# A change to a kernel

A Trainium2 kernel in Tile. Each change is traced through the code before it is run; then its result is given, and at the end why.

## The inputs

From the reference program:

~~~python
kernel_name = 'mk_seq_preln_d1_jaxref_r4_7d0c1f'
~~~

The reference program's inputs, by name, type and shape:

~~~text
L0_attn_dense: float32 [4, 1024, 256]
L0_attn_adj_rows: int32 [32768]
L0_attn_adj_cols: int32 [32768]
L0_attn_adj_vals: float32 [32768]
L0_attn_wq: float32 [256, 64]
L0_attn_wk: float32 [256, 64]
L0_attn_wv_w: float32 [256, 256]
L0_attn_wv_b: float32 [256]
L0_attn_qkv_w: float32 [256, 1536]
L0_attn_out_w: float32 [512, 256]
L0_attn_out_b: float32 [256]
L0_attn_conv_w: float32 [8, 1, 33, 1]
L0_ffn_Wr: float32 [8, 256]
L0_ffn_W1: float32 [8, 1024, 256]
L0_ffn_W2: float32 [8, 256, 1024]
L0_ffn_W3: float32 [8, 1024, 256]
~~~

## The kernel

This version passes the check below. Parts that the changes do not touch are left out, as marked.

~~~python
from contextlib import ExitStack, nullcontext
import concourse.bass as bass
import concourse.tile as tile
from concourse import bass_isa, mybir
from concourse.masks import make_identity
from concourse._compat import with_exitstack
F32 = mybir.dt.float32
BF16 = mybir.dt.bfloat16
I32 = mybir.dt.int32
AF = mybir.ActivationFunctionType
ALU = mybir.AluOpType
AX = mybir.AxisListType
PSUM = bass.MemoryType.PSUM
DRAM = bass.MemoryType.DRAM
P = 128
B, N, D = 4, 1024, 256
NT = N // P
KD = D // P
H, DH, M = 8, 64, 64
NP = H // 2
# ... lines 21 to 23 left out
E = 32768
EC = E // P
CC = 88
EG = 8
DQ = 64
PL = 2
REST = 8
KB = 22
NX, FF = 8, 1024
NF = FF // P
NR = NX - 1
REG = B * N
NS = B * N // P + NR
# ... lines 37 to 42 left out
def tile_kernel(
# ... lines 44 to 52 left out
    wv_b: bass.AP,
    qkv_w: bass.AP,
    out_w: bass.AP,
    out_b: bass.AP,
    conv_rev: bass.AP,
    wr_t: bass.AP,
    w1_t: bass.AP,
    w2_t: bass.AP,
    w3_t: bass.AP,
    out: bass.AP,
):
    nc = tc.nc
    mm = nc.tensor.matmul
    def pool(name, bufs=1, **kw):
        return tc.tile_pool(name=name, bufs=bufs, **kw)
    const = ctx.enter_context(pool("const"))
    main = ctx.enter_context(pool("main", 8))
# ... lines 70 to 80 stand in the diff
    nc.gpsimd.memset(eps, EPS)
    ones = const.tile([P, P], F32, name="ones")
    nc.gpsimd.memset(ones, 1.0)
    iota_i = const.tile([P, P], I32, name="iota_i")
    nc.gpsimd.iota(iota_i, pattern=[[1, P]], base=0, channel_multiplier=0)
    iota = const.tile([P, P], F32, name="iota")
    nc.vector.tensor_copy(iota, iota_i)
    desc = const.tile([P, NX - 1], F32, name="desc")
    nc.vector.tensor_scalar(desc, iota[:, : NX - 1], -1.0, float(NX - 1), ALU.mult, ALU.add)
    identb = const.tile([P, P], BF16, name="identb")
    nc.vector.tensor_copy(identb, ident)
    def norm_stats(xt, t, what):
        mv = main.tile([P, B, 2], F32, tag="mv", name=f"mv{what}{t}", bufs=2)
        for b in range(B):
            st = main.tile([P, 6], F32, tag="st", name=f"st{what}{t}_{b}", bufs=4)
            nc.vector.bn_stats(st, xt[:, b, :])
            nc.vector.bn_aggr(mv[:, b, :], st)
        rstd = main.tile([P, B], F32, tag="rstd" + what, name=f"rstd{what}{t}")
        nmr = main.tile([P, B], F32, tag="nmr" + what, name=f"nmr{what}{t}")
        std = main.tile([P, B], F32, tag="std", name=f"std{what}{t}", bufs=2)
        nc.scalar.activation(std, mv[:, :, 1], AF.Sqrt, bias=eps)
        nc.vector.reciprocal(rstd, std)
        nc.vector.scalar_tensor_tensor(nmr, mv[:, :, 0], -1.0, rstd, ALU.mult, ALU.mult)
        return rstd, nmr
    def evac(i, dst, src, scale=None):
        if i % 2:
            if scale is None:
                nc.scalar.copy(dst, src)
            else:
                nc.scalar.activation(dst, src, AF.Copy, scale=scale)
        elif scale is None:
# ... lines 112 to 118 stand in the diff
    conv_d = dram.tile([H, P * (CW + 1)], F32, name="conv_d")
    edges_end = ctx.enter_context(ExitStack())
    ed = edges_end.enter_context(pool("edges"))
    row_lo = ed.tile([P, EC], BF16, name="row_lo")
# ... lines 123 to 128 stand in the diff
    qkT = ed.tile([P, N], F32, name="qkT")
    keys = [ed.tile([P, EC], F32, name=f"key{i}") for i in range(3)]
    packed = [ed.tile([P, CC], F32, name=f"packed{i}") for i in range(3)]
    cell = ed.tile([P, CC], I32, name="cell")
    pval = ed.tile([P, CC], F32, name="pval")
    most = ed.tile([P, 1], F32, name="most")
    over = ed.tile([P, 1], I32, name="over")
    one_lo = ed.tile([P, CC // 4, 32, 4], BF16, name="one_lo")
    one_hi = ed.tile([P, 32, CC], BF16, name="one_hi")
    def split3(dst, src, tmp):
        for i in range(3):
            nc.vector.tensor_copy(dst(i), src)
# ... lines 141 to 147 stand in the diff
        nc.vector.tensor_scalar(place, rows_i, P - 1, None, ALU.bitwise_and)
        nc.vector.tensor_copy(row_lo, place)
        nc.vector.tensor_scalar(place, rows_i, 7, None, ALU.arith_shift_right)
        nc.vector.tensor_copy(row_hi, place)
        nc.vector.tensor_scalar(rf, rows_i, 0.0, float(N - 1), ALU.max, ALU.min)
        nc.vector.tensor_tensor(rin, rf, rows_i, ALU.is_equal)
        cf, neg = wide("cf"), wide("neg")
        nc.vector.tensor_scalar(neg, vals, 0.0, None, ALU.not_equal)
        nc.vector.tensor_tensor(rin, rin, neg, ALU.mult)
        nc.vector.tensor_scalar(neg, cols_i, 0.0, float(N), ALU.is_lt, ALU.mult)
        nc.vector.tensor_tensor(cf, cols_i, neg, ALU.add)
        nc.vector.tensor_scalar(cf, cf, 0.0, float(N - 1), ALU.max, ALU.min)
        nc.vector.tensor_scalar(neg, cf, float(N - 1), None, ALU.is_equal)
        nc.vector.tensor_tensor(neg, neg, rin, ALU.mult)
        nc.vector.tensor_tensor(rin, rin, neg, ALU.subtract)
        n = et.tile([P, 1], F32, name="n")
# ... lines 164 to 171 stand in the diff
        for i, key in enumerate(keys):
            if i:
                bits = vals.bitcast(I32)
                if i == 1:
                    nc.vector.tensor_scalar(
                        what, bits, 16, 0xFFFF, ALU.arith_shift_right, ALU.bitwise_and
                    )
                else:
                    nc.vector.tensor_scalar(what, bits, 0xFFFF, None, ALU.bitwise_and)
            nc.vector.tensor_tensor(what, what, place, ALU.bitwise_or)
            nc.vector.tensor_tensor(key.bitcast(I32), what, mask, ALU.bitwise_and)
        nc.vector.tensor_tensor(neg, neg, vals, ALU.mult)
        split3(lambda i: last3[:, i], neg, neg)
# ... lines 185 to 188 left out
    def value(val, picked, b):
        _, b1, b2 = (s.bitcast(I32) for s in picked)
# ... lines 191 to 216 left out
    def edge_hots(et):
        lo, hi = et.tile([P, CC], BF16, name="lo5"), et.tile([P, CC], BF16, name="hi5")
        b = et.tile([P, CC], I32, name="hb")
        none = et.tile([P, CC], F32, name="hnone")
        b0 = packed[0].bitcast(I32)
        nc.vector.tensor_scalar(none, packed[0], 0.0, float(N * N), ALU.is_equal, ALU.mult)
        nc.vector.tensor_scalar(b, b0, 31, None, ALU.bitwise_and)
        nc.vector.tensor_tensor(lo, b, none, ALU.add)
        nc.vector.tensor_scalar(b, b0, 5, 31, ALU.logical_shift_right, ALU.bitwise_and)
        nc.vector.tensor_copy(hi, b)
        shape = [P, CC // 4, 32, 4]
        nc.vector.tensor_tensor(
            one_lo, lo.rearrange("p (g e) -> p g e", e=4).unsqueeze(2).to_broadcast(shape),
            iota_x[:, 0:32, 0:4].unsqueeze(1).to_broadcast(shape), ALU.is_equal,
        )
        shape = [P, 32, CC // 8, 8]
        nc.vector.tensor_tensor(
            one_hi.rearrange("p r (g e) -> p r g e", e=8),
            hi.rearrange("p (g e) -> p g e", e=8).unsqueeze(1).to_broadcast(shape),
            iota_x[:, 0:32, 0:8].unsqueeze(2).to_broadcast(shape), ALU.is_equal,
        )
    def edge_last(et, ps, gs):
        for g in gs:
            cs = slice(g * 16, g * 16 + 16)
            oh = et.tile([P, P, 16], BF16, tag="ohl", name=f"ohl{g}")
            nc.vector.tensor_tensor(
                oh, row_lo[:, cs].unsqueeze(1).to_broadcast([P, P, 16]), iota_x, ALU.is_equal
            )
            hi = et.tile([P, NT, 16], BF16, tag="hil", name=f"hil{g}")
            nc.vector.tensor_tensor(
                hi, row_hi[:, cs].unsqueeze(1).to_broadcast([P, NT, 16]), iota_x[:, 0:NT, :],
                ALU.is_equal,
            )
            rt = et.tile([P, 3, NT, 16], BF16, tag="rtl", name=f"rtl{g}")
            shape = [P, 3, NT, 16]
            nc.vector.tensor_tensor(
                rt, last3[:, :, cs].unsqueeze(2).to_broadcast(shape),
                hi.unsqueeze(1).to_broadcast(shape), ALU.mult,
            )
            pb = ps.tile([P, 512], F32, tag="ps", name=f"pl3_{g}")
            for i in range(16):
                mm(pb[:, 0 : 3 * NT], lhsT=oh[:, :, i],
                   rhs=rt[:, :, :, i].rearrange("p k h -> p (k h)"), start=(i == 0), stop=(i == 15))
            pbv = pb[:, 0 : 3 * NT].rearrange("p (k h) -> p h k", h=NT)
            if g:
                add = et.tile([P, NT], F32, tag="ladd", name=f"ladd{g}", bufs=2)
                nc.vector.tensor_reduce(add, pbv, AX.X, ALU.add)
                nc.vector.tensor_tensor(lastv, lastv, add, ALU.add)
            else:
                nc.vector.tensor_reduce(lastv, pbv, AX.X, ALU.add)
    iota_x = ed.tile([P, P, 16], BF16, name="iota_x")
    nc.vector.tensor_copy(iota_x, iota.unsqueeze(2).to_broadcast([P, P, 16]))
    with ExitStack() as at:
        wp = at.enter_context(pool("aw"))
# ... lines 271 to 307 stand in the diff
                nc.sync.dma_start(
# ... lines 309 to 324 stand in the diff
        nc.gpsimd.memset(near, 1.0)
        L = N // M
        nc.gpsimd.affine_select(
            out=near, in_=near, pattern=[[P, 4], [-L, 32]], compare_op=ALU.is_ge, fill=0.0,
            base=0, channel_multiplier=1,
        )
        nc.gpsimd.affine_select(
            out=near, in_=near, pattern=[[-P, 4], [L, 32]], compare_op=ALU.is_ge, fill=0.0,
            base=L - 1, channel_multiplier=-1,
        )
        jbd = ap.tile([P, P], F32, name="jbd", bufs=1)
        nc.gpsimd.memset(jbd, 0.0)
        nc.gpsimd.memset(jbd[0:64, 0:64], 1.0)
        nc.gpsimd.memset(jbd[64:128, 64:128], 1.0)
        qbd = ap.tile([P, NP, B, P], F32, name="qbd", bufs=1)
        kbd = ap.tile([P, NP, P], F32, name="kbd", bufs=1)
        xbd = wp.tile([P, NP, P], F32, name="xbd")
# ... lines 342 to 372 stand in the diff
        pT = ap.tile([P, KD, B, M], F32, name="pT", bufs=1)
        pt = ps.tile([P, KD, B, M], F32, tag="ps", name="ptl")
        for b in range(B):
            if b % 2:
                nc.scalar.activation(pl_x[:, b], pool_x[0:M, b], AF.Identity, bias=mean_l[:, b : b + 1])
            else:
                nc.vector.tensor_scalar(pl_x[:, b], pool_x[0:M, b], mean_l[:, b : b + 1], None, ALU.add)
# ... lines 380 to 386 stand in the diff
            for g in gs:
# ... lines 388 to 404 stand in the diff
            for i in range(2):
                f0 = i * H * DH + c * P
                for k in range(KD):
                    mm(pl[:, i, :], lhsT=wqk8[:, k, f0 : f0 + P],
                       rhs=pT[:, k].rearrange("p b m -> p (b m)"),
                       start=(k == 0), stop=(k == KD - 1))
            plv = pl.rearrange("p i (b m) -> p i b m", b=B)
            for j in range(2):
                r = slice(64 * j, 64 * j + 64)
                nc.vector.tensor_scalar_mul(qbd[r, c, :, r], plv[r, 0], DH ** -0.5 / L)
                nc.scalar.activation(kbd[r, c, r], plv[r, 1, 0], AF.Copy, scale=1.0 / L)
            nc.scalar.activation(klt[:, c], plv[:, 1], AF.Copy, scale=1.0 / L)
        a2 = ap.tile([P, B * NP, M], F32, name="a2", bufs=1)
        rsum = wp.tile([P, B * NP], F32, name="rsum")
        for h2 in range(2):
            pa2 = ps.tile([P, 8, M], F32, tag="ps", name=f"pa2_{h2}")
# ... lines 421 to 423 left out
            mx = ap.tile([P, 8], F32, tag="mx", name=f"mx2_{h2}")
            nc.vector.tensor_reduce(mx, pa2, AX.X, ALU.max)
            av = a2[:, h2 * 8 : h2 * 8 + 8, :]
            nc.vector.tensor_tensor(av, pa2, mx.unsqueeze(2).to_broadcast([P, 8, M]), ALU.subtract)
            nc.scalar.activation(av, av, AF.Exp)
            sm = ap.tile([P, 8], F32, tag="sm", name=f"sm2_{h2}")
# ... lines 430 to 437 left out
        for h2 in range(2):
# ... lines 439 to 449 left out
        g1 = hw.tile([P, KD, H * M], F32, name="g1")
        g3 = hw.tile([P, KD, H * M], F32, name="g3")
        for k in range(KD):
            for dst, wt, l, scale in ((g3, wT[1], qbd[:, :, 0, :], None), (g1, wT[0], kbd, DH ** -0.5)):
                pg = ps.tile([P, NP, P], F32, tag="ps", name="pg_lm")
# ... lines 455 to 460 left out
            pt = ps.tile([P, NP, P], F32, tag="ps", name=f"pto{k}")
# ... lines 462 to 465 left out
        pw = ps.tile([P, NP, P], F32, tag="ps", name="pwox")
# ... lines 467 to 471 left out
        pw = ps.tile([P, NP, P], F32, tag="ps", name="pbqk")
# ... lines 473 to 483 left out
        def prod(name, lhsT, rhs):
            pz = psz.tile([P, NP, P], F32, tag="pz", name=name)
# ... lines 486 to 491 left out
        pxt = psz.tile([P, NP, P], F32, tag="pz", name="pxt")
# ... lines 493 to 497 left out
        nc.scalar.activation(zT, xbd, AF.Copy, scale=isc)
        stt = nc.vector.scalar_tensor_tensor
        for it in range(PINV):
            psq = prod(f"psq{it}", za, za)
            zu = zt("zu", f"zu{it}")
            stt(zu, za, 7.0, psq, ALU.mult, ALU.subtract)
            if it < PINV - 1:
                sq = zt("sq", f"sq{it}")
                nc.scalar.activation(sq, psq, AF.Copy, scale=0.25)
                zy = zt("zy", f"zy{it}")
                stt(zy, za, 13.0 / 15.0, psq, ALU.mult, ALU.subtract)
                pza = prod(f"pza{it}", sq, zu)
                zn = zt("za", f"za_{it + 1}")
                stt(zn, zy, 3.75, pza, ALU.mult, ALU.add)
            zw = zt("zw", f"zw{it}")
            stt(zw, za, -15.0, id13.unsqueeze(1).to_broadcast([P, NP, P]), ALU.mult, ALU.add)
            nc.vector.tensor_tensor(zw, zw, prod(f"pzu{it}", za, zu), ALU.add)
# ... lines 515 to 520 stand in the diff
            for k in range(KD):
# ... lines 522 to 531 stand in the diff
                cs = slice(n2 * 512, n2 * 512 + 512)
                for k in range(KD):
                    mm(p3[:, cs], lhsT=g3[:, k, c * P : (c + 1) * P], rhs=d0T[:, k, cs],
                       start=(k == 0), stop=(k == KD - 1))
            mx3 = hp.tile([P, 1], F32, tag="mx3", name=f"mx3_{c}")
            nc.vector.tensor_reduce(mx3, p3, AX.X, ALU.max, negate=True)
            e3 = hp.tile([P, N], F32, tag="e3", name=f"e3_{c}", bufs=1)
# ... lines 539 to 551 stand in the diff
                   start=(s == 0), stop=(s == NT - 1))
# ... lines 553 to 580 stand in the diff
        zb = xbd
        nc.vector.tensor_copy(zb, pzb)
        inv.close()
        ep = at.enter_context(pool("edges2", 2))
        for n2 in range(2):
            lo, hi = n2 * 512, n2 * 512 + 512
            for c in range(NP):
                po = ps.tile([P, 512], F32, tag="ps", name=f"po{c}_{n2}")
                mm(po, lhsT=zb[:, c, :], rhs=a1T[:, c, lo:hi], start=True, stop=False)
                for j in range(2):
                    h = 2 * c + j
                    reach = []
                    for s in range(NT):
                        o0 = s * P - CK // 2
                        a, b = max(o0, lo), min(o0 + CW, hi)
                        if a < b:
                            reach.append((s, a, b, a - o0))
# ... lines 598 to 602 left out
        for n2 in range(2):
            cs = slice(n2 * 512, n2 * 512 + 512)
            pq = ps.tile([P, 512], F32, tag="ps", name=f"pqk{n2}")
            for k in range(KD):
                mm(pq, lhsT=wqk[:, k, :], rhs=d0T[:, k, cs], start=(k == 0), stop=False)
            for c in range(NP):
                mm(pq, lhsT=wox[:, c, :], rhs=a1T[:, c, cs], start=False, stop=(c == NP - 1))
            nc.scalar.activation(qkT[:, cs], pq, AF.Identity, bias=bqk)
        for n2 in range(2):
            ts = slice(n2 * 4, n2 * 4 + 4)
            pt = ps.tile([P, 4, P], F32, tag="ps", name=f"ptq{n2}")
            for i in range(4):
                s = n2 * 4 + i
                nc.tensor.transpose(pt[:, i, :], qkT[:, s * P : (s + 1) * P], ident)
            nc.scalar.copy(kn[:, ts], pt[:, :, DQ:])
            nc.vector.tensor_scalar_mul(qn[:, ts], pt[:, :, 0:DQ], 0.125)
        nc.sync.dma_start(out=k_d.rearrange("(t p) d -> p t d", p=P), in_=kn)
        pce = ps.tile([P, 512], F32, tag="ps", name="pce")
# ... lines 621 to 632 stand in the diff
        for h in range(4):
            mm(pn[:, 0:NT], lhsT=spread[:, h, :], rhs=edges[:, :, h], start=(h == 0), stop=False)
        onesb = wp.tile([P, 1], BF16, name="onesb")
        nc.vector.memset(onesb, 1.0)
        av = []
        for c in range(NT):
            av.append(late.tile([P, N], F32, tag="T", name=f"av{c}"))
            for i in range(PL):
                ac = ep.tile([P, N], F32, tag="ac", name=f"ac{c}_{i}") if i else av[c]
                nc.sync.dma_start(out=ac, in_=a_v[i][:, c])
                nz = ep.tile([P, NT, P], BF16, tag="nz", name=f"nz{c}_{i}")
                nc.vector.tensor_scalar(
                    nz.rearrange("p t r -> p (t r)"), ac, 0.0, None, ALU.not_equal
                )
                if i:
                    nc.vector.tensor_tensor(nz, nz, before, ALU.add)
                before = nz
                if i:
                    nc.vector.tensor_tensor(av[c], av[c], ac, ALU.add)
            for t in range(NT):
                mm(pn[:, t : t + 1], lhsT=nz[:, t, :], rhs=onesb,
                   start=False, stop=(c == NT - 1 and t == NT - 1))
# ... lines 655 to 677 stand in the diff
            col4.unsqueeze(2).to_broadcast([P, 4, 32]), ALU.mult,
        )
        lo_t = ep.tile([P, CC // 4, P], BF16, name="lo_t", bufs=1)
        for g in range(0, CC // 4, 8):
            n = min(8, CC // 4 - g)
            pt = ps.tile([P, 8, P], BF16, tag="ps", name=f"plo{g}")
            for i in range(n):
                nc.tensor.transpose(
                    pt[:, i, :], one_lo[:, g + i].rearrange("p l c -> p (l c)"), identb
                )
            nc.scalar.copy(lo_t[:, g : g + n, :], pt[:, 0:n, :])
        hit = ep.tile([P, CC], F32, name="hit", bufs=1)
        for g in range(0, CC, 16):
            n = min(16, CC - g)
            pk = ps.tile([P, 16, 32], F32, tag="ps", name=f"pk{g}")
# ... lines 693 to 696 left out
            hx = ep.tile([P, 16, 32], F32, tag="hx", name=f"hx{g}")
# ... lines 698 to 701 left out
            nc.vector.tensor_reduce(hit[:, g : g + n], hx[:, 0:n, :], AX.X, ALU.add)
        nbad = wp.tile([P, 1], F32, name="nbad")
        nc.vector.tensor_reduce(nbad, hit, AX.X, ALU.add)
        worst = wp.tile([P, 1], F32, name="worst")
        nc.gpsimd.partition_all_reduce(worst, nbad, P, bass_isa.ReduceOp.max)
        nc.vector.tensor_scalar(worst, worst, float(EG), 0.0, ALU.subtract, ALU.max)
        nc.vector.scalar_tensor_tensor(over, most, float(CC), worst, ALU.subtract, ALU.max)
        taken = ep.tile([P, CC], I32, name="taken", bufs=1)
        nc.vector.tensor_scalar(taken, hit, -1.0, None, ALU.mult)
# ... lines 711 to 716 stand in the diff
                mm(px, lhsT=a1T[:, c, t * P : (t + 1) * P], rhs=wo[:, c, :],
                   start=(c == 0), stop=(c == NP - 1))
            nc.vector.tensor_tensor(xg[:, t, :], px, outb, ALU.add)
    rc_ = ctx.enter_context(pool("r", side="right"))
    wpool = ctx.enter_context(pool("w", 2, side="right"))
    ph = ctx.enter_context(pool("ph", 4, space=PSUM))
    po_ = ctx.enter_context(pool("po", 2, space=PSUM))
    pm = ctx.enter_context(pool("pm", 2, space=PSUM))
    latest = [None]
# ... lines 726 to 746 left out
    nc.gpsimd.affine_select(
        out=low, in_=low, pattern=[[1, P]], compare_op=ALU.is_gt, fill=0.0,
        base=0, channel_multiplier=-1,
# ... lines 750 to 760 left out
            pt = pm.tile([P, B, P], F32, tag="pm", name=f"ptv{name}_{k}")
# ... lines 762 to 778 left out
    with ExitStack() as tl:
        sp = tl.enter_context(pool("s", 2))
        tok_i = sp.tile([P, NT * B], I32, name="tok_i", bufs=1)
        nc.gpsimd.iota(tok_i, pattern=[[P, NT], [N, B]], base=0, channel_multiplier=1)
        nc.vector.tensor_copy(tok, tok_i)
        own_i = sp.tile([P, 1], I32, name="own_i", bufs=1)
        nc.gpsimd.iota(own_i, pattern=[[1, 1]], base=0, channel_multiplier=1)
# ... lines 786 to 789 left out
        for rows in meta_d.rearrange("(q p c) w -> q p c w", q=8, p=P):
# ... lines 791 to 796 left out
        def direct(keys, name, acc, first, last):
            def some(what, dt=F32):
                return sp.tile([P, EG], dt, tag="d" + what, name=f"d{what}{name}")
# ... lines 800 to 816 left out
            shape = [P, EG, P]
            nc.vector.tensor_tensor(
                oh, lo.unsqueeze(2).to_broadcast(shape), iota.unsqueeze(1).to_broadcast(shape),
                ALU.is_equal,
            )
            hv = sp.tile([P, EG, NT], F32, tag="hv", name=f"hv{name}")
            shape = [P, EG, NT]
            nc.vector.tensor_tensor(
                hv, hi.unsqueeze(2).to_broadcast(shape),
                iota[:, 0:NT].unsqueeze(1).to_broadcast(shape), ALU.is_equal,
            )
            nc.vector.tensor_tensor(hv, hv, dv.unsqueeze(2).to_broadcast(shape), ALU.mult)
            for i in range(EG):
                kv = sp.tile([P, NT, DQ], F32, tag="kv", name=f"kv{name}_{i}")
                shape = [P, NT, DQ]
                nc.vector.tensor_tensor(
                    kv, hv[:, i, :].unsqueeze(2).to_broadcast(shape),
                    kg[:, i, :].unsqueeze(1).to_broadcast(shape), ALU.mult,
# ... lines 835 to 860 stand in the diff
        dot(term, pg)
        nc.vector.tensor_tensor(ar, ar, term, ALU.add)
        for t in range(2):
            rstd, nmr = stats[t]
            ln = sp.tile([P, B, D], F32, tag="ln", name=f"ln{t}", bufs=1)
            for b in range(B):
                nc.scalar.activation(
                    ln[:, b, :], x[t][:, b, :], AF.Identity, bias=nmr[:, b : b + 1],
                    scale=rstd[:, b : b + 1],
                )
            values(t, turned(sp, ln, f"e{t}"), ph, "ph")
        beyond = nc.values_load(over[0:1, 0:1], min_val=0, max_val=EC)
        with tc.If(beyond > 0):
            pg = ph.tile([P, NT, DQ], F32, tag="ph", name="pg_more")
            more = [packed] * (CC // EG - 1) + [keys] * ((EC - CC) // EG)
# ... lines 876 to 885 left out
        nc.scalar.activation(alpha, ar, AF.Exp, bias=amx, accum_out=asum)
        pt = pm.tile([P, 512], F32, tag="pm", name="ptot")
# ... lines 888 to 897 left out
    def place(t, sel, gate):
        seen = tp.tile([P, B + 1, NR], F32, tag="seen", name=f"seen{t}", bufs=2)
        pt = pm.tile([P, 512], F32, tag="pm", name=f"ppl{t}")
# ... lines 901 to 904 left out
        before = pt[:, 0:w].rearrange("p (b e) -> p b e", b=B)
# ... lines 906 to 930 left out
    def prologue(t):
        rstd, nmr = stats[t]
        xt = x[t]
# ... lines 934 to 965 left out
            pt = pm.tile([P, B, P], F32, tag="pm", name=f"pty{t}_{k}")
# ... lines 967 to 969 left out
        plg = pm.tile([P, 512], F32, tag="pm", name=f"plg{t}")[:, 0 : B * NX].rearrange(
            "p (b e) -> p b e", b=B
        )
# ... lines 973 to 980 left out
        mx, sm = small("gmx", 1), small("gsm", 1)
# ... lines 982 to 1002 left out
    def slots():
# ... lines 1004 to 1031 left out
        shape = [P, NS, NR]
# ... lines 1033 to 1042 left out
        pt = pm.tile([P, 512], F32, tag="pm", name="pmg")
# ... lines 1044 to 1050 left out
    def up(t, hs, fs):
        w1, w3, _ = w_all
        rhs = yT[t].rearrange("p k b n -> p k (b n)")
        for f in fs:
            pa = ph.tile([P, 512], F32, tag="ph", name=f"pa{t}_{f}")
            pb = ph.tile([P, 512], F32, tag="ph", name=f"pb{t}_{f}")
# ... lines 1057 to 1087 left out
        pt = pm.tile([P, KD, P], F32, tag="pm", name=f"pys{s}")
# ... lines 1089 to 1093 left out
    def slot_up(s, w, yst, half):
        w1, w3 = w
        fs = slice(half * 512, half * 512 + 512)
        pa = ph.tile([P, 512], F32, tag="ph", name=f"sa{s}_{half}")
        pb = ph.tile([P, 512], F32, tag="ph", name=f"sb{s}_{half}")
        for dst, wt in ((pa, w1), (pb, w3)):
# ... lines 1100 to 1107 left out
        pt = pm.tile([P, 512], F32, tag="pm", name=f"pht{s}_{half}")
# ... lines 1109 to 1129 left out
    for t in range(NT):
# ... lines 1131 to 1137 left out
        else:
            tab, ids, gate, full = slots()
            rows = {s: slot_rows(s, "ys", y_d) for s in range(3)}
# ... lines 1141 to 1193 left out
def kernel(**inputs):
# ... lines 1195 to 1219 left out
    for name, v in given.items():
        v = np.ascontiguousarray(v)
        arrays[f"in_{name}"] = v
        args.append(nc.dram_tensor(f"in_{name}", v.shape, mybir.dt.from_np(v.dtype), kind="ExternalInput").ap())
    args.append(nc.dram_tensor("out_0", (B, N, D), F32, kind="ExternalOutput").ap())
# ... lines 1225 to 1228 left out
~~~

## The check

Each version is built for the chip and then run in the instruction-level simulator with its race detector on. The run must end, and the outputs must be finite and agree with the reference within bounds. A version can fail by a data race, a semaphore race, a deadlock, NaN or inf, wrong values, a read of memory that it has not written, or a refusal by the build. The simulator fills memory that was never written with NaN and refuses most reads of bytes that still belong to an earlier tile. Tile gives a tile its slot at its first write; tiles of one tag take their slots in the order in which the code first writes them, while other ready work may be reordered; a deadlock over slots is found when the kernel is built. The race detector takes semaphore waits and drains, with what follows from them, as order. Queue order serves between TensorE's matmuls and transposes, except in the row-tile case below; on another engine it does not order a compute instruction's write after an earlier compute instruction's read, whatever the distance. It also counts as data races, when nothing orders them, two engines on one PSUM bank and 32-partition quadrant, reads included; two matmuls from different row tiles of one tiling mode into one bank and quadrant; and two Pool instructions in which different Q7 cores both read or both write the same 16 partitions, the cores being counted from each operand's start partition. A wait on an engine's compute instruction covers its earlier compute instructions. Most reads of SBUF or PSUM bytes last written under another tensor's name are refused, padding included.

## Change 1, to the kernel above

~~~diff
--- before.py
+++ after.py
@@ -70,11 +70,15 @@
     dram = ctx.enter_context(pool("dram", space=DRAM))
     dense_v = dense.rearrange("b (t p) d -> p t b d", p=P)
     out_v = out.rearrange("b (t p) d -> p t b d", p=P)
-    x = []
-    for t in range(NT):
-        xt = main.tile([P, B, D], F32, tag="x", name=f"x{t}")
-        nc.sync.dma_start(out=xt, in_=dense_v[:, t])
-        x.append(xt)
+    xa = const.tile([P, NT, B, D], F32, name="xa")
+    for b in range(B):
+        nc.sync.dma_start(out=xa[:, :, b, :], in_=dense_v[:, :, b, :])
+    x = [xa[:, t] for t in range(NT)]
+    heads, fresh = ExitStack(), ExitStack()
+    hw = heads.enter_context(pool("headsw", side="right"))
+    eb = fresh.enter_context(pool("edgesin", side="right"))
+    zero = eb.tile([P, N // 2], F32, name="zero")
+    nc.gpsimd.memset(zero, 0.0)
     ident = const.tile([P, P], F32, name="ident")
     make_identity(nc, ident)
     eps = const.tile([P, 1], F32, name="eps")
@@ -112,7 +116,7 @@
             nc.vector.tensor_copy(dst, src)
         else:
             nc.vector.tensor_scalar_mul(dst, src, scale)
-    stats, scattered = [], []
+    scattered = []
     xg = const.tile([P, NT, D], F32, name="xg")
     a_d = [dram.tile([N * N, 1], F32, name=f"a_d{i}") for i in range(PL)]
     k_d = dram.tile([N, DQ], F32, name="k_d")
@@ -123,6 +127,7 @@
     row_hi = ed.tile([P, EC], BF16, name="row_hi")
     last3 = ed.tile([P, 3, EC], BF16, name="last3")
     lastv = ed.tile([P, NT], F32, name="lastv")
+    ar = ed.tile([P, NT], F32, name="ar")
     good = ed.tile([P, NT], F32, name="good")
     qn = ed.tile([P, NT, DQ], F32, name="qn")
     kn = ed.tile([P, NT, DQ], F32, name="kn")
@@ -141,7 +146,7 @@
             if i < 2:
                 nc.vector.tensor_tensor(tmp, src, dst(i), ALU.subtract)
                 src = tmp
-    def edge_keys(et, rows_i, cols_i, vals):
+    def edge_keys(et, rows_i, cols_i, vals, slot):
         def wide(name, dt=F32):
             return et.tile([P, EC], dt, name=name, bufs=1)
         place, rf, rin = wide("place", I32), wide("rf"), wide("rin")
@@ -164,8 +169,7 @@
         nc.vector.tensor_reduce(n, rin, AX.X, ALU.add)
         nc.gpsimd.partition_all_reduce(most, n, P, bass_isa.ReduceOp.max)
         mask = cols_i
-        nc.gpsimd.iota(place, pattern=[[-1, EC]], base=EC - 1 + 64, channel_multiplier=0)
-        nc.vector.tensor_scalar(place, place, KB, None, ALU.logical_shift_left)
+        nc.vector.tensor_scalar(place, slot, KB, None, ALU.logical_shift_left)
         nc.vector.tensor_scalar(mask, rin, -1.0, None, ALU.mult)
         what = rows_i
         nc.vector.scalar_tensor_tensor(what, cf, float(N), rf, ALU.mult, ALU.add)
@@ -271,37 +275,18 @@
         ps = at.enter_context(pool("aps", 4, space=PSUM))
         psz = at.enter_context(pool("apz", 2, space=PSUM))
         psw = at.enter_context(pool("apw", 1, space=PSUM))
-        pre, heads, fresh = ExitStack(), ExitStack(), ExitStack()
+        pre = ExitStack()
         ap = pre.enter_context(pool("pre", 2))
-        hw = heads.enter_context(pool("headsw", side="right"))
-        eb = fresh.enter_context(pool("edgesin", side="right"))
         rows_i = eb.tile([P, EC], I32, name="rows_i")
         cols_i = eb.tile([P, EC], I32, name="cols_i")
         vals = eb.tile([P, EC], F32, name="vals")
         for dst, src in ((rows_i, adj_rows), (cols_i, adj_cols), (vals, adj_vals)):
             nc.scalar.dma_start(out=dst, in_=src.rearrange("(p c) -> p c", c=EC))
+        slot = eb.tile([P, EC], I32, name="slot")
+        nc.gpsimd.iota(slot, pattern=[[-1, EC]], base=EC - 1 + 64, channel_multiplier=0)
         qkv_v = qkv_w.rearrange("(k p) f -> p k f", p=P)
         wqk8 = ap.tile([P, KD, 2 * H * DH], F32, name="wqk8", bufs=1)
         nc.scalar.dma_start(out=wqk8, in_=qkv_v[:, :, 0 : 2 * H * DH])
-        wv8 = hw.tile([P, KD, H * DH], F32, name="wv8")
-        nc.scalar.dma_start(out=wv8, in_=qkv_v[:, :, 2 * H * DH :])
-        wo = wp.tile([P, NP, D], F32, name="wo")
-        nc.scalar.dma_start(out=wo, in_=out_w.rearrange("(c p) d -> p c d", p=P))
-        wqk = wp.tile([P, KD, P], F32, name="wqk")
-        nc.scalar.dma_start(out=wqk[:, :, 0:DQ], in_=wq.rearrange("(k p) d -> p k d", p=P))
-        nc.scalar.dma_start(out=wqk[:, :, DQ:], in_=wk.rearrange("(k p) d -> p k d", p=P))
-        outb = const.tile([P, D], F32, name="outb")
-        nc.scalar.dma_start(out=outb, in_=out_b.partition_broadcast(P))
-        outbT = wp.tile([P, KD], F32, name="outbT")
-        nc.scalar.dma_start(out=outbT, in_=out_b.rearrange("(k p) -> p k", p=P))
-        wv_sb = const.tile([P, KD, D], F32, name="wv_sb")
-        nc.scalar.dma_start(out=wv_sb, in_=wv_w.rearrange("(k p) d -> p k d", p=P))
-        wvb = const.tile([P, D], F32, name="wvb")
-        nc.scalar.dma_start(out=wvb, in_=wv_b.partition_broadcast(P))
-        wr_sb = const.tile([P, KD, NX], F32, name="wr_sb")
-        nc.scalar.dma_start(out=wr_sb, in_=wr_t.rearrange("(k p) e -> p k e", p=P))
-        zero = ap.tile([P, N // 2], F32, name="zero", bufs=1)
-        nc.gpsimd.memset(zero, 0.0)
         a_v = [a.rearrange("(c p r) o -> p c (r o)", p=P, r=N) for a in a_d]
         for a in a_v:
             for half in range(2):
@@ -309,16 +294,33 @@
                     out=a[:, :, half * 512 : half * 512 + 512],
                     in_=zero.unsqueeze(1).to_broadcast([P, NT, 512]),
                 )
-        nc.gpsimd.dma_start(
+        wv8 = hw.tile([P, KD, H * DH], F32, name="wv8")
+        nc.sync.dma_start(out=wv8, in_=qkv_v[:, :, 2 * H * DH :])
+        wo = wp.tile([P, NP, D], F32, name="wo")
+        nc.sync.dma_start(out=wo, in_=out_w.rearrange("(c p) d -> p c d", p=P))
+        wqk = wp.tile([P, KD, P], F32, name="wqk")
+        nc.sync.dma_start(out=wqk[:, :, 0:DQ], in_=wq.rearrange("(k p) d -> p k d", p=P))
+        nc.sync.dma_start(out=wqk[:, :, DQ:], in_=wk.rearrange("(k p) d -> p k d", p=P))
+        outb = const.tile([P, D], F32, name="outb")
+        nc.sync.dma_start(out=outb, in_=out_b.partition_broadcast(P))
+        outbT = wp.tile([P, KD], F32, name="outbT")
+        nc.sync.dma_start(out=outbT, in_=out_b.rearrange("(k p) -> p k", p=P))
+        wv_sb = const.tile([P, KD, D], F32, name="wv_sb")
+        nc.sync.dma_start(out=wv_sb, in_=wv_w.rearrange("(k p) d -> p k d", p=P))
+        wvb = const.tile([P, D], F32, name="wvb")
+        nc.sync.dma_start(out=wvb, in_=wv_b.partition_broadcast(P))
+        wr_sb = const.tile([P, KD, NX], F32, name="wr_sb")
+        nc.sync.dma_start(out=wr_sb, in_=wr_t.rearrange("(k p) e -> p k e", p=P))
+        nc.sync.dma_start(
             out=conv_d.rearrange("h (p x) -> p h x", x=CW + 1),
             in_=zero[:, 0 : CW + 1].unsqueeze(1).to_broadcast([P, H, CW + 1]),
         )
-        nc.gpsimd.dma_start(
+        nc.sync.dma_start(
             out=conv_d.rearrange("h (p x) -> p h x", x=CW + 1)[:, :, 0:CK],
             in_=conv_rev.unsqueeze(0).to_broadcast([P, H, CK]),
         )
         band = wp.tile([P, H, CW], F32, name="band")
-        nc.gpsimd.dma_start(
+        nc.sync.dma_start(
             out=band, in_=conv_d[:, 0 : P * CW].rearrange("h (p j) -> p h j", j=CW)
         )
         near = ap.tile([P, 4, 32], F32, name="near", bufs=1)
@@ -342,31 +344,61 @@
         bbd = wp.tile([P, NP, P], F32, name="bbd")
         for z in (qbd, kbd, xbd, bbd):
             nc.gpsimd.memset(z, 0.0)
+        wT = []
+        for i in range(2):
+            wt = ap.tile([P, NP, D], F32, name=f"wT{i}", bufs=1)
+            wT.append(wt)
+            for h2 in range(2):
+                pt = ps.tile([P, 2, D], F32, tag="ps", name=f"ptw{i}_{h2}")
+                for j in range(2):
+                    f0 = i * H * DH + (2 * h2 + j) * P
+                    for k in range(KD):
+                        nc.tensor.transpose(pt[:, j, k * P : (k + 1) * P], wqk8[:, k, f0 : f0 + P], ident)
+                nc.scalar.copy(wt[:, 2 * h2 : 2 * h2 + 2], pt)
+        lane_i = wp.tile([P, 1], I32, name="lane_i")
+        nc.gpsimd.iota(lane_i, pattern=[[1, 1]], base=0, channel_multiplier=1)
         d0T = wp.tile([P, KD, N], F32, name="d0T")
         pool_x = psw.tile([P, B, D], F32, tag="wide", name="pool_x")
         pool_m = psz.tile([P, NP, P], F32, tag="pz", name="pool_m")[:, 0, 0:B]
+        mva = ap.tile([P, B, NT, 2], F32, name="mva", bufs=1)
+        rstda = const.tile([P, NT, B], F32, name="rstda")
+        nmra = const.tile([P, NT, B], F32, name="nmra")
+        stats = [(rstda[:, t], nmra[:, t]) for t in range(NT)]
+        for b in range(B):
+            for t in range(NT):
+                st = main.tile([P, 6], F32, tag="st", name=f"sta{b}_{t}", bufs=4)
+                nc.vector.bn_stats(st, x[t][:, b, :])
+                nc.vector.bn_aggr(mva[:, b, t, :], st)
+            rstd, nmr = rstda[:, :, b], nmra[:, :, b]
+            std = main.tile([P, NT], F32, tag="stda", name=f"stda{b}", bufs=2)
+            nc.scalar.activation(std, mva[:, b, :, 1], AF.Sqrt, bias=eps)
+            nc.vector.reciprocal(rstd, std)
+            nc.vector.scalar_tensor_tensor(nmr, mva[:, b, :, 0], -1.0, rstd, ALU.mult, ALU.mult)
+            gw = ap.tile([P, 2, 4, 32], F32, tag="gw", name=f"gw{b}")
+            shape = [P, 2, 4, 32]
+            nc.gpsimd.tensor_tensor(
+                gw, near.unsqueeze(1).to_broadcast(shape),
+                rstd.rearrange("p (a i) -> p a i", i=4).unsqueeze(3).to_broadcast(shape), ALU.mult,
+            )
+            for t in range(NT):
+                a, i = divmod(t, 4)
+                mm(pool_x[32 * a : 32 * a + 32, b, :], lhsT=gw[:, a, i], rhs=x[t][:, b, :],
+                   start=(i == 0 and b % 2 == 0), stop=(i == 3 and b % 2 == 1))
+            for t in range(NT) if b == 0 else ():
+                d0 = ap.tile([P, D], F32, tag="d0", name=f"d0_{t}")
+                nc.scalar.activation(
+                    d0, x[t][:, 0, :], AF.Identity, bias=nmr[:, t : t + 1], scale=rstd[:, t : t + 1]
+                )
+                pt = ps.tile([P, 512], F32, tag="ps", name=f"ptr{t}")[:, 0 : KD * P].rearrange(
+                    "p (k n) -> p k n", k=KD
+                )
+                for k in range(KD):
+                    nc.tensor.transpose(pt[:, k, :], d0[:, k * P : (k + 1) * P], ident)
+                nc.scalar.copy(d0T[:, :, t * P : (t + 1) * P], pt)
         for t in range(NT):
-            rstd, nmr = norm_stats(x[t], t, "a")
-            stats.append((rstd, nmr))
-            i, rows = t % 4, slice(32 * (t // 4), 32 * (t // 4) + 32)
-            gw = ap.tile([P, B, 32], F32, tag="gw", name=f"gw{t}")
-            shape = [P, B, 32]
-            nc.vector.tensor_tensor(
-                gw, near[:, i].unsqueeze(1).to_broadcast(shape),
-                rstd.unsqueeze(2).to_broadcast(shape), ALU.mult,
-            )
-            for b in range(B):
-                mm(pool_x[rows, b, :], lhsT=gw[:, b, :], rhs=x[t][:, b, :],
-                   start=(i == 0 and b % 2 == 0), stop=(i == 3 and b % 2 == 1))
-            mm(pool_m[rows], lhsT=near[:, i], rhs=nmr, start=(i == 0), stop=(i == 3))
-            d0 = ap.tile([P, D], F32, tag="d0", name=f"d0_{t}")
-            nc.scalar.activation(d0, x[t][:, 0, :], AF.Identity, bias=nmr[:, 0:1], scale=rstd[:, 0:1])
-            pt = ps.tile([P, 512], F32, tag="ps", name=f"ptr{t}")[:, 0 : KD * P].rearrange(
-                "p (k n) -> p k n", k=KD
-            )
-            for k in range(KD):
-                nc.tensor.transpose(pt[:, k, :], d0[:, k * P : (k + 1) * P], ident)
-            nc.scalar.copy(d0T[:, :, t * P : (t + 1) * P], pt)
+            a, i = divmod(t, 4)
+            mm(pool_m[32 * a : 32 * a + 32], lhsT=near[:, i], rhs=nmra[:, t, :],
+               start=(i == 0), stop=(i == 3))
         mean_l = ap.tile([M, B], F32, name="mean_l", bufs=1)
         nc.vector.tensor_copy(mean_l, pool_m[0:M])
         pl_x = ap.tile([M, B, D], F32, name="pl_x", bufs=1)
@@ -380,7 +412,7 @@
             for k in range(KD):
                 nc.tensor.transpose(pt[:, k, b, :], pl_x[:, b, k * P : (k + 1) * P], ident[0:M, 0:M])
         nc.vector.tensor_copy(pT, pt)
-        edge_keys(eb, rows_i, cols_i, vals)
+        edge_keys(eb, rows_i, cols_i, vals, slot)
         fresh.close()
         hp = heads.enter_context(pool("heads", 2, side="right"))
         def picks(gs):
@@ -388,17 +420,6 @@
                 pick(keys, [s[:, g * 8 : g * 8 + 8] for s in packed])
             edge_pack(ed, slice(gs.start * 8, gs.stop * 8))
         picks(range(0, 2))
-        wT = []
-        for i in range(2):
-            wt = ap.tile([P, NP, D], F32, name=f"wT{i}", bufs=1)
-            wT.append(wt)
-            for h2 in range(2):
-                pt = ps.tile([P, 2, D], F32, tag="ps", name=f"ptw{i}_{h2}")
-                for j in range(2):
-                    f0 = i * H * DH + (2 * h2 + j) * P
-                    for k in range(KD):
-                        nc.tensor.transpose(pt[:, j, k * P : (k + 1) * P], wqk8[:, k, f0 : f0 + P], ident)
-                nc.scalar.copy(wt[:, 2 * h2 : 2 * h2 + 2], pt)
         klt = ap.tile([P, NP, B, M], F32, name="klt", bufs=1)
         for c in range(NP):
             pl = ps.tile([P, 2, B * M], F32, tag="ps", name=f"pl{c}")
@@ -515,6 +536,21 @@
             zTn = zt("zT", f"zT_{it + 1}")
             nc.scalar.activation(zTn, prod(f"pzT{it}", zw, zT), AF.Copy, scale=0.25)
             za, zT = zn, zTn
+        spread = wp.tile([32, 4, P], F32, name="spread")
+        nc.vector.memset(spread, 0.0)
+        for h in range(4):
+            nc.vector.tensor_scalar(
+                spread[:, h, 32 * h : 32 * h + 32], ident[0:32, 0:32], -1.0, None, ALU.mult
+            )
+        nc.vector.tensor_scalar(lane_i, lane_i, 3, None, ALU.bitwise_and)
+        lane = wp.tile([P, 1], F32, name="lane")
+        nc.vector.tensor_copy(lane, lane_i)
+        col4 = wp.tile([P, 4], F32, name="col4")
+        nc.vector.tensor_scalar(col4, iota[:, 0:4], lane, None, ALU.is_equal)
+        fan = wp.tile([P, 4, 32, 4], BF16, name="fan")
+        nc.vector.tensor_copy(
+            fan, ident.rearrange("p (h l) -> p h l", l=32).unsqueeze(3).to_broadcast([P, 4, 32, 4])
+        )
         v = wp.tile([P, NT, H * DH], F32, name="v")
         for s in range(NT):
             pv = ps.tile([P, 512], F32, tag="ps", name=f"pv{s}")
@@ -522,10 +558,34 @@
                 mm(pv, lhsT=d0T[:, k, s * P : (s + 1) * P], rhs=wv8[:, k, :],
                    start=(k == 0), stop=(k == KD - 1))
             evac(s, v[:, s, :], pv)
-        picks(range(2, 5))
-        picks(range(5, 8))
-        picks(range(8, CC // 8))
         edge_hots(ed)
+        a1T = ap.tile([P, NP, N], F32, name="a1T", bufs=1)
+        p1 = {}
+        def score(s):
+            p1[s] = psz.tile([P, H, M], F32, tag="pz", name=f"p1_{s}")
+            for k in range(KD):
+                mm(p1[s].rearrange("p h m -> p (h m)"), lhsT=d0T[:, k, s * P : (s + 1) * P],
+                   rhs=g1[:, k, :], start=(k == 0), stop=(k == KD - 1))
+        def soft(s):
+            mx = hp.tile([P, H], F32, tag="mx", name=f"mx1_{s}")
+            nc.vector.tensor_reduce(mx, p1[s], AX.X, ALU.max, negate=True)
+            a1 = hp.tile([P, H, M], F32, tag="a1", name=f"a1_{s}")
+            sm = hp.tile([P, H], F32, tag="sm", name=f"sm1_{s}")
+            for h in range(H):
+                nc.scalar.activation(a1[:, h, :], p1[s][:, h, :], AF.Exp, bias=mx[:, h : h + 1],
+                                     accum_out=sm[:, h : h + 1])
+            nc.vector.reciprocal(sm, sm)
+            nc.vector.tensor_tensor(a1, a1, sm.unsqueeze(2).to_broadcast([P, H, M]), ALU.mult)
+            if s + 1 < NT:
+                score(s + 1)
+            pt = ps.tile([P, NP, P], F32, tag="ps", name=f"pt1_{s}")
+            for c in range(NP):
+                nc.tensor.transpose(
+                    pt[:, c, :], a1[:, 2 * c : 2 * c + 2, :].rearrange("p j m -> p (j m)"), ident
+                )
+            evac(1, a1T[:, :, s * P : (s + 1) * P], pt)
+        todo = [range(2, 4), range(4, 6), range(6, 8), range(8, CC // 8)]
+        score(0)
         for c in range(NP):
             p3 = psw.tile([P, N], F32, tag="wide", name=f"p3_{c}")
             for n2 in range(2):
@@ -539,13 +599,17 @@
             s3 = hp.tile([P, 1], F32, tag="s3", name=f"s3_{c}")
             nc.scalar.activation(e3, p3, AF.Exp, bias=mx3, accum_out=s3)
             nc.vector.reciprocal(s3, s3)
+            soft(2 * c)
+            edge_last(hp, ps, range(4 * c, 4 * c + 2))
             e3T = hp.tile([P, NT, P], F32, tag="e3T", name=f"e3T{c}", bufs=1)
             for n2 in range(2):
                 pt = ps.tile([P, 4, P], F32, tag="ps", name=f"pt3_{c}_{n2}")
                 for i in range(4):
                     s = n2 * 4 + i
                     nc.tensor.transpose(pt[:, i, :], e3[:, s * P : (s + 1) * P], ident)
-                evac(n2, e3T[:, n2 * 4 : n2 * 4 + 4, :], pt)
+                evac(1, e3T[:, n2 * 4 : n2 * 4 + 4, :], pt)
+            soft(2 * c + 1)
+            edge_last(hp, ps, range(4 * c + 2, 4 * c + 4))
             pb = ps.tile([P, P], F32, tag="ps", name=f"pb{c}")
             for s in range(NT):
                 mm(pb, lhsT=e3T[:, s, :], rhs=v[:, s, c * P : (c + 1) * P],
@@ -553,28 +617,7 @@
             for j in range(2):
                 r = slice(64 * j, 64 * j + 64)
                 nc.vector.tensor_scalar(bbd[r, c, r], pb[r, r], s3[r, :], None, ALU.mult)
-        a1T = ap.tile([P, NP, N], F32, name="a1T", bufs=1)
-        for s in range(NT):
-            p1 = ps.tile([P, H, M], F32, tag="ps", name=f"p1_{s}")
-            for k in range(KD):
-                mm(p1.rearrange("p h m -> p (h m)"), lhsT=d0T[:, k, s * P : (s + 1) * P],
-                   rhs=g1[:, k, :], start=(k == 0), stop=(k == KD - 1))
-            mx = hp.tile([P, H], F32, tag="mx", name=f"mx1_{s}")
-            nc.vector.tensor_reduce(mx, p1, AX.X, ALU.max)
-            a1 = hp.tile([P, H, M], F32, tag="a1", name=f"a1_{s}")
-            nc.vector.tensor_tensor(a1, p1, mx.unsqueeze(2).to_broadcast([P, H, M]), ALU.subtract)
-            nc.scalar.activation(a1, a1, AF.Exp)
-            sm = hp.tile([P, H], F32, tag="sm", name=f"sm1_{s}")
-            nc.vector.tensor_reduce(sm, a1, AX.X, ALU.add)
-            nc.vector.reciprocal(sm, sm)
-            nc.vector.tensor_tensor(a1, a1, sm.unsqueeze(2).to_broadcast([P, H, M]), ALU.mult)
-            pt = ps.tile([P, NP, P], F32, tag="ps", name=f"pt1_{s}")
-            for c in range(NP):
-                nc.tensor.transpose(
-                    pt[:, c, :], a1[:, 2 * c : 2 * c + 2, :].rearrange("p j m -> p (j m)"), ident
-                )
-            evac(1, a1T[:, :, s * P : (s + 1) * P], pt)
-            edge_last(hp, ps, range(2 * s, 2 * s + 2))
+            picks(todo[c])
         heads.close()
         late = ctx.enter_context(pool("late", 8, side="right"))
         pzb = prod("pzb", zT, bbd)
@@ -621,12 +664,6 @@
         for i in range(CC):
             mm(pce[0:32, 0:32], lhsT=one_lo[:, i // 4, :, i % 4], rhs=one_hi[:, :, i],
                start=(i == 0), stop=(i == CC - 1))
-        spread = ep.tile([32, 4, P], F32, name="spread", bufs=1)
-        nc.gpsimd.memset(spread, 0.0)
-        for h in range(4):
-            nc.vector.tensor_scalar(
-                spread[:, h, 32 * h : 32 * h + 32], ident[0:32, 0:32], -1.0, None, ALU.mult
-            )
         edges = wp.tile([32, NT, 4], F32, name="edges")
         nc.vector.tensor_copy(edges.rearrange("p t h -> p (t h)"), pce[0:32, 0:32])
         pn = ps.tile([P, 512], F32, tag="ps", name="pn")
@@ -655,23 +692,12 @@
         nc.vector.tensor_scalar(good, pn[:, 0:NT], -0.5, None, ALU.is_gt)
         bad = wp.tile([P, NT], BF16, name="bad")
         nc.vector.tensor_scalar(bad, pn[:, 0:NT], -0.5, None, ALU.is_lt)
-        fan = ep.tile([P, 4, 32, 4], BF16, name="fan", bufs=1)
-        nc.vector.tensor_copy(
-            fan, ident.rearrange("p (h l) -> p h l", l=32).unsqueeze(3).to_broadcast([P, 4, 32, 4])
-        )
         ptab = ps.tile([P, 512], F32, tag="ps", name="ptab")[:, 0:32].rearrange(
             "p (t h) -> p t h", h=4
         )
         for h in range(4):
             mm(ptab[:, :, h], lhsT=fan[:, h].rearrange("p l c -> p (l c)"), rhs=bad,
                start=(h == 0), stop=(h == 3))
-        lane_i = wp.tile([P, 1], I32, name="lane_i")
-        nc.gpsimd.iota(lane_i, pattern=[[1, 1]], base=0, channel_multiplier=1)
-        nc.vector.tensor_scalar(lane_i, lane_i, 3, None, ALU.bitwise_and)
-        lane = wp.tile([P, 1], F32, name="lane")
-        nc.vector.tensor_copy(lane, lane_i)
-        col4 = wp.tile([P, 4], F32, name="col4")
-        nc.vector.tensor_scalar(col4, iota[:, 0:4], lane, None, ALU.is_equal)
         table = ep.tile([P, 4, 32], BF16, name="table", bufs=1)
         nc.vector.tensor_tensor(
             table, ptab.rearrange("p t h -> p (t h)").unsqueeze(1).to_broadcast([P, 4, 32]),
@@ -711,6 +737,18 @@
         for s3 in packed:
             b = s3.bitcast(I32)
             nc.vector.tensor_tensor(b, b, taken, ALU.bitwise_and)
+        gq = ep.tile([DQ, N], F32, name="gq", bufs=1)
+        for n2 in range(2):
+            pg = ps.tile([P, 512], F32, tag="ps", name=f"pg{n2}")
+            cs = slice(n2 * 512, n2 * 512 + 512)
+            for c in range(NT):
+                mm(pg[0:DQ, :], lhsT=kn[:, c, :], rhs=av[c][:, cs], start=(c == 0), stop=(c == NT - 1))
+            nc.vector.scalar_tensor_tensor(gq[:, cs], pg[0:DQ, :], 0.125, qkT[0:DQ, cs], ALU.mult, ALU.mult)
+        pa = ps.tile([P, 512], F32, tag="ps", name="par")
+        for t in range(NT):
+            mm(pa[:, t : t + 1], lhsT=gq[:, t * P : (t + 1) * P], rhs=ones[0:DQ, 0:1],
+               start=(t == 0), stop=(t == NT - 1))
+        nc.vector.tensor_tensor(ar, pa[:, 0:NT], good, ALU.mult)
         for t in range(NT):
             px = ps.tile([P, D], F32, tag="ps", name=f"px{t}")
             for c in range(NP):
@@ -835,26 +873,13 @@
                 )
                 mm(acc, lhsT=oh[:, i, :], rhs=kv,
                    start=(first and i == 0), stop=(last and i == EG - 1))
-        ar = sp.tile([P, NT], F32, name="ar", bufs=1)
         term = sp.tile([P, NT], F32, name="term", bufs=1)
         lastk = sp.tile([P, P], F32, name="lastk", bufs=1)
         nc.vector.tensor_copy(lastk, ident[:, P - 1 : P].to_broadcast([P, P]))
-        gq = sp.tile([DQ, N], F32, name="gq", bufs=1)
-        for n2 in range(2):
-            pg = ph.tile([P, 512], F32, tag="ph", name=f"pg{n2}")
-            cs = slice(n2 * 512, n2 * 512 + 512)
-            for c in range(NT):
-                mm(pg[0:DQ, :], lhsT=kn[:, c, :], rhs=av[c][:, cs], start=(c == 0), stop=(c == NT - 1))
-            nc.vector.scalar_tensor_tensor(gq[:, cs], pg[0:DQ, :], 0.125, qkT[0:DQ, cs], ALU.mult, ALU.mult)
-        pa = pm.tile([P, 512], F32, tag="pm", name="par")
-        for t in range(NT):
-            mm(pa[:, t : t + 1], lhsT=gq[:, t * P : (t + 1) * P], rhs=ones[0:DQ, 0:1],
-               start=(t == 0), stop=(t == NT - 1))
         pk = pm.tile([P, 512], F32, tag="pm", name="pkl")
         mm(pk[:, 0:DQ], lhsT=lastk, rhs=kn[:, NT - 1, :], start=True, stop=True)
         dot(term, pk[:, 0:DQ].unsqueeze(1).to_broadcast([P, NT, DQ]))
         nc.vector.tensor_tensor(lastv, lastv, term, ALU.mult)
-        nc.vector.tensor_tensor(ar, pa[:, 0:NT], good, ALU.mult)
         nc.vector.tensor_tensor(ar, ar, lastv, ALU.add)
         pg = ph.tile([P, NT, DQ], F32, tag="ph", name="pg_bad")
         direct(packed, "", pg, True, True)
~~~

### Trace

**Step 1. Inventory, in diff order.**
- x: eight `main` tiles become one `const` tile `xa` [128, 8, 4, 256], loaded by four DMAs. `hw` and `eb` open earlier; `zero` moves to `eb`.
- `stats` list removed here; `ar` is added to `ed`.
- `edge_keys` takes `slot` and shifts it into `place`.
- Weight, conv and band DMAs move to sync; the iota goes into `slot`.
- `wT` transposes and the `lane_i` iota move up; statistics run b-outer into `mva`, `rstda`, `nmra`; `gw` is computed on gpsimd; `pool_x`, `pool_m` matmuls are reordered.
- `spread`, `lane`, `col4`, `fan` move into `wp`, ahead of `v`.
- The three `picks` calls before `edge_hots(ed)` are deleted. `score`/`soft` use `psz` tag "pz". The c loop interleaves `soft`, `edge_last`, and `picks(todo[c])` at its end.
- `gq`, `par`, `ar` move into the attention block.

**Step 2. xa and its views.** Size per partition is 8·4·256·4 = 32768 bytes, equal to eight slots of 4096. DMA b writes `xa[:, :, b, :]`, dim 0 being partitions and the source `dense_v[:, :, b, :]` having the same [128, 8, 256] shape. `x[t][:, b, :]` reads a region that load b wrote. All 32 (t, b) blocks are covered by b = 0..3.

**Step 3. Early right-side pools.** The right stack is hw, then eb; `fresh.close()` frees eb before hp opens. Is `zero` read after that close? Its readers are the a_v fills and the conv_d fill, all issued before `edge_keys`, and Tile's release waits for every accessor. `slot` is written by the iota and read in `edge_keys(eb, rows_i, cols_i, vals, slot)`. Its value is the old expression EC-1+64-c, so the keys are unchanged.

**Step 4. conv_d.** Zero fill, CK fill and band load are three sync DMAs on one DRAM tile. Queue order alone would not order them, as the Trainium skill's DMA page says of two DMAs through one engine; Tile, however, tracks the write-write and write-read pairs on `conv_d` and emits waits.

**Step 5. Statistics.** For b=0, t=0..7, `bn_aggr(mva[:, b, t, :], st)` fills the eight pairs that `mva[:, b, :, 1]` then reads. `rstd` = `rstda[:, :, 0]` is [128, 8]; split "(a i)" it is [128, 2, 4], broadcast to [128, 2, 4, 32], and `near` [128, 4, 32] matches. All operands of the gpsimd multiply lie in SBUF, so GpSimd can reach them. `gw[:, a, i]` is 32 columns.

**Step 6. pool_x flags.** The tile is 4096 bytes, two banks: b 0,1 and b 2,3. Trip b=0, t=0 has start, clearing bank 0, quadrant 0; t=4 clears quadrant 1. For b=1, t=0 there is no start, and the PSUM page's rule is that clear bits mean overwrite; columns 256..511 were cleared and not yet written, so b=1 overwrites first and adds afterwards. Trip b=2 clears only the second bank. At b=3, t=7 stop is set. Would b=1 disturb b=0? Its columns are disjoint. The sums are right.

**Step 7. pool_m.** `rhs=nmra[:, t, :]` is [128, 4], complete after the b loop; starts come at i=0 for quadrants 0 and 1. `mean_l` copies rows 0..63, both covered.

**Step 8. psz slots.** Two slots. `score(0)` writes p1_0; `soft(0)` reads it, and `score(1)` takes the other slot. p1_2 waits for readers of p1_0, all written earlier in the code. The last, p1_7, is scored in soft(6) and read in soft(7). There is no circular wait. Bank total is 4 + 2 + 2 = 8.

**Step 9. The packed columns.** Which columns of `packed` exist when `edge_hots(ed)` runs? `pick(keys, [s[:, g * 8 : g * 8 + 8] for s in packed])` writes eight columns per g. Before the call only `picks(range(0, 2))` remains, so columns 0..15 are written. The deleted calls covered g = 2..10, columns 16..87. The replacements, `todo = [range(2, 4), range(4, 6), range(6, 8), range(8, CC // 8)]`, run at the end of loop trips c = 0..3, all after `edge_hots(ed)`.

`edge_hots` reads the whole tile: `nc.vector.tensor_scalar(none, packed[0], 0.0, float(N * N), ALU.is_equal, ALU.mult)`, then `b0 = packed[0].bitcast(I32)` in `b0, 31`. That is 88 columns, of which 72 have no writer yet. Could Tile move the later picks ahead? A writer placed later in the code is a write-after-read successor of this read, so it stays behind it.

**Step 10. Could an unseen line fill them?** The bodies of `pick` and `edge_pack` are partly left out, but the printed callers give each its slice, and the old calls partition 2..10 exactly, so no other picks fit between. An unseen memset of `packed` cannot be excluded outright; even then `one_lo` and `one_hi` for columns 16..87 would encode the fill and never be rebuilt, while the `pce` loop consumes all CC of them. The edges counted there would be missing, and `good`, `bad` and `hit` would go wrong.

**Step 11. Remaining places.** `spread`, `fan`, `col4` have writers before their readers, and `lane_i` is written by the earlier iota. `soft` with negated max as bias and `accum_out` per head gives the same softmax; a1T columns s = 0..7 are all written before `po`. `edge_last` covers g = 4c..4c+3, thus 0..15, with g=0 first. `gq` reads `kn`, `av`, `qkT`, all already written, and `ar` is in `ed`, written before `direct`. The `wp`/`ep` space total cannot be formed from the printed lines.

**Step 12. Weighing.** One fault is certain on every schedule: the one-hot build reads 72 columns of `packed[0]` before any pick writes them. It should appear first as a read of unwritten bytes (NaN fill), ahead of any NaN or wrong count that would follow from it. The forecast is failure by such a read, with wrong values as the alternative if an unseen fill exists.

Verdict before the run: it reads memory that it has not written, or goes out of bounds (chance of passing: 3 in 100).

### Result

The version read memory that it had not written, or went out of bounds.

~~~text
RuntimeError: Attempt to read data for sbuf tensor packed0_113 (id: 28) accessed memory that's partially uninitialized
~~~

## Trying a fix

Step 9 already found this fault: `packed0_113 (id: 28)` is `packed[0]`, and "partially uninitialized" fits its columns 16..87, unwritten at `edge_hots(ed)`. The one-hot build must follow the last `picks(todo[c])`; moving that call keeps the interleaved picks.

~~~diff
--- before.py
+++ after.py
@@ -559,5 +559,4 @@
                    start=(k == 0), stop=(k == KD - 1))
             evac(s, v[:, s, :], pv)
-        edge_hots(ed)
         a1T = ap.tile([P, NP, N], F32, name="a1T", bufs=1)
         p1 = {}
@@ -619,4 +618,5 @@
                 nc.vector.tensor_scalar(bbd[r, c, r], pb[r, r], s3[r, :], None, ALU.mult)
             picks(todo[c])
+        edge_hots(ed)
         heads.close()
         late = ctx.enter_context(pool("late", 8, side="right"))
~~~

After trip c = 3 all 88 columns have been written, and the first readers of `one_lo` and `one_hi`, the `pce` matmuls, still come later. The tiles of `edge_hots` stay in `ed`, which outlives the loop, so no space total changes. The remaining risk is a race or wrong value that the first read hid, in the reordered statistics, the scores or the earlier `gq`; the printed lines show none, so a pass is likely. Chance of passing: 85 in 100.

The patched version passed the check.

The run confirms that building the one-hots after the fourth `picks(todo[c])` cures the fault; on a chip the patched version was not run. Every column now has a writer before the whole-tile read, and the interleaved picks stay. That each `pick` fills its slice is read from its call, since its body is left out; the pass agrees with it. What is given up is a one-hot build placed ahead of the c loop. Putting the picks back ahead of `edge_hots(ed)` would also fill the tile first, but it would undo their interleaving. The change's other hunks passed only together, so none is proven alone.

## Why change 1 failed

The deciding rule is the checker's: for most reads, bytes must be written, under the tensor's own name, before they are read. Before the change, three `picks` calls ahead of `edge_hots(ed)` completed the tile.

A chip would be harmed too (not run): columns 16..87 of `one_lo` and `one_hi` would encode leftover bytes, nothing rebuilds them, and `pce` sums all `CC` columns.

The trace in hindsight. The forecast before the run was right, and Step 9 decided it; its count and its order hold. One item of Step 1 is partly false: only `spread` and `fan` move into `wp` (from `ep`), while `lane` and `col4` were in `wp` already and are only written earlier. Its item on the DMAs is too broad: of the weight loads, `wqk8` stays on `nc.scalar`. The forecast does not rest on it.

Step 10 rested on the left-out bodies of `pick` and `edge_pack` and kept open an unseen fill of `packed`. The message settles that for `packed[0]`: part of it was unwritten at a read. Step 11 could not form the `wp`/`ep` space total. The failing version got past the build, and the patched version keeps those tiles and passes, so space is no fault there.

To carry over. When calls that fill parts of a tile are moved later, list every reader of any of those parts between the old and new places, and check that each part it reads is written before it.
